# A change to a kernel

A Trainium2 kernel in raw Bass. Each change is traced through the code before it is run; then its result is given, and at the end why.

## The inputs

From the reference program:

~~~python
kernel_name = 'mk_decoder_postln_d1_seqx_r4_e032c2'
~~~

The reference program's inputs, by name, type and shape:

~~~text
x: float32 [4, 1024, 256]
ctx_1024: float32 [4, 154, 256]
L0_attn_Wq: float32 [256, 256]
L0_attn_Wk: float32 [256, 256]
L0_attn_Wv: float32 [256, 256]
L0_attn_Wo: float32 [256, 256]
L0_xattn_Wq: float32 [16, 256, 16]
L0_xattn_bq: float32 [16, 16]
L0_xattn_Wk: float32 [16, 256, 16]
L0_xattn_bk: float32 [16, 16]
L0_xattn_Wv: float32 [16, 256, 16]
L0_xattn_bv: float32 [16, 16]
L0_xattn_Wo: float32 [256, 256]
L0_xattn_bo: float32 [256]
L0_ffn_w_gate: float32 [704, 256]
L0_ffn_w_up: float32 [704, 256]
L0_ffn_w_down: float32 [256, 704]
~~~

## The kernel

This version passes the check below. Parts that the changes do not touch are left out, as marked.

~~~python
import concourse.bass as bass
from concourse import mybir
from contextlib import ExitStack
FP32 = mybir.dt.float32
BF16 = mybir.dt.bfloat16
U32 = mybir.dt.uint32
ALU = mybir.AluOpType
ACT = mybir.ActivationFunctionType
X = mybir.AxisListType.X
BATCH, SEQ, HID = 4, 1024, 256
HEADS, HD = 16, 16
CTX = 154
FF = 704
WINDOW = 256
P = 128
CHUNK = 512
NCHUNK = SEQ // CHUNK
TILES = CHUNK // P
YBANKS = TILES * HID // CHUNK
KT = HID // P
PAIRS = HEADS // 2
GROUPS = HEADS // 4
ROWS = 100
# ... lines 24 to 26 left out
CTXP = 160
CTX2 = CTX - P
BLK = 16
XB, HB = HID // BLK, FF // BLK
FFT = -(-FF // P)
FFR = FF - (FFT - 1) * P
# ... lines 33 to 39 stand in the diff
    def value(self, it, k):
        return it * (self.per * self.unit) + (k * self.unit + 1)
def pass_slots(rows, with_probs, with_rows):
    lag = ROW_LAG if with_probs else 0
    slots = []
    for slot in range(PAIRS + 2 if with_probs else PAIRS):
        r = slot - lag
        units = range(r * rows // PAIRS, (r + 1) * rows // PAIRS) if with_rows and 0 <= r < PAIRS else range(0)
        slots.append((slot if with_probs else None, units))
    return slots
def row_unit(n, cross):
    if cross:
        return n // PAIRS, n % PAIRS, 1
    window, r = n // 12, n % 12
    return (2 * window, 2 * r, 2) if r < 4 else (2 * window + 1, r - 4, 1)
def build_program(nc, t):
    ctx = ExitStack()
    with ctx, nc.allow_non_contiguous_dma(reason="small strided weight loads"):
        def sb(name, shape, dt=FP32):
            return ctx.enter_context(nc.sbuf_tensor(name, shape, dt))
        def pb(name, shape, dt=FP32):
            return ctx.enter_context(nc.psum_tensor(name, shape, dt))
        owned = {"sync": [], "tensor": [], "scalar": [], "vector": [], "gpsimd": []}
        def sig(engine, name, per, unit=1):
            sem = ctx.enter_context(nc.semaphore(name))
            owned[engine].append(sem)
            return Signal(sem, per, unit)
        def scratch(name, shape, dt):
            return nc.dram_tensor(name, shape, dt, kind="Internal").ap()
        x1_d = scratch("x1_d", (BATCH * NCHUNK, CHUNK, HID), FP32)
        x2_d = scratch("x2_d", (BATCH * NCHUNK, CHUNK, HID), FP32)
        q_d = [scratch(f"q_d{c}", (2, HID, CHUNK), BF16) for c in range(NCHUNK)]
        k_d = scratch("k_d", (2, HID, WINDOW), BF16)
        kx_d = scratch("kx_d", (2, HID, CTX), BF16)
# ... lines 74 to 77 left out
        bias_e = sb("bias_e", [3, 3])
        bias3 = sb("bias3", [3, 4, HID], BF16)
        ones3 = sb("ones3", [3, CHUNK], BF16)
# ... lines 81 to 85 left out
        w_f = sb("w_f", [P, 8, KT, HID])
        w_hi = sb("w_hi", [P, 8, KT, HID], BF16)
        w_lo = sb("w_lo", [P, 8, KT, HID], BF16)
        area_f = sb("area_f", [P, 24 * CHUNK])
        area_b = sb("area_b", [P, NCHUNK * PAIRS * CHUNK], BF16)
        def carver(area):
            taken = [0]
            def carve(*dims):
                n = 1
                for d in dims:
                    n *= d
                part = area[:, taken[0]:taken[0] + n]
                taken[0] += n
                assert taken[0] <= area.shape[1]
                if len(dims) == 1:
                    return part
# ... lines 102 to 112 stand in the diff
        o_tok = [carve(TILES, GROUPS, 4, HD) for c in range(NCHUNK)]
        res = [carve(TILES, HID) for c in range(NCHUNK)]
        carve = carver(area_b)
        q_rows = [carve(PAIRS, CHUNK) for c in range(NCHUNK)]
        xT_hi = [sb(f"xT_hi{c}", [P, KT, CHUNK], BF16) for c in range(NCHUNK)]
        xT_lo = [sb(f"xT_lo{c}", [P, KT, CHUNK], BF16) for c in range(NCHUNK)]
        cT_f = sb("cT_f", [P, KT, CTX])
        cT_hi = sb("cT_hi", [P, KT, CTX], BF16)
        cT_lo = sb("cT_lo", [P, KT, CTX], BF16)
        q_hi = [sb(f"q_hi{c}", [P, KT, CHUNK], BF16) for c in range(NCHUNK)]
        q_lo = [sb(f"q_lo{c}", [P, KT, CHUNK], BF16) for c in range(NCHUNK)]
        k_hi = sb("k_hi", [P, KT, WINDOW], BF16)
        k_lo = sb("k_lo", [P, KT, WINDOW], BF16)
        k_rows_m = sb("k_rows_m", [P, PAIRS, 2, WINDOW], BF16)
        k_rows_p = sb("k_rows_p", [P, PAIRS, 2, WINDOW], BF16)
        kx_rows_m = sb("kx_rows_m", [P, PAIRS, 2, CTXP], BF16)
        kx_rows_p = sb("kx_rows_p", [P, PAIRS, 2, CTXP], BF16)
        v_sb = sb("v_sb", [P, 2, HEADS, 32])
        vx_sb = sb("vx_sb", [P, HEADS, 32])
        vx_tmp = sb("vx_tmp", [CTX2, HID])
        vx_blk = sb("vx_blk", [P, GROUPS, P])
        nmax = [sb(f"nmax{c}", [P, TILES, 2, PAIRS]) for c in range(NCHUNK)]
        nm_hi = [sb(f"nm_hi{c}", [HEADS, CHUNK], BF16) for c in range(NCHUNK)]
        nm_lo = [sb(f"nm_lo{c}", [HEADS, CHUNK], BF16) for c in range(NCHUNK)]
        oT_raw = [sb(f"oT_raw{i}", [P, CHUNK]) for i in range(2)]
        rsum = [sb(f"rsum{i}", [P, TILES, 4, 1]) for i in range(2)]
        o_hi = sb("o_hi", [P, KT, CHUNK], BF16)
        o_lo = sb("o_lo", [P, KT, CHUNK], BF16)
# ... lines 141 to 145 left out
        psum = pb("psum", [P, 8, CHUNK])
# ... lines 147 to 150 left out
        wg_f = [sb(f"wg_f{i}", [P, FFT, HID]) for i in range(2)]
        wd_f = sb("wd_f", [P, KT, FF])
        flat_w = w_f[:, :, :, :].rearrange("p a k n -> p (a k n)")
        wq_m = [flat_w[:, 0:FFT * HID], flat_w[:, FFT * HID:2 * FFT * HID], sb("wd_m", [P, KT * FF])[:, :]]
        wq_s = sb("wq_s", [P, 3, FFT * XB])
        wq_r = sb("wq_r", [P, 3, FFT * XB])
        wdT = [sb(f"wdT{part}", [P, FFT, HID], BF16) for part in ("hi", "lo")]
        carve = carver(area_b)
        wgT = [[carve(KT, FF) for part in ("hi", "lo")] for i in range(2)]
        fT_hi, fT_lo = [[carve(KT, P) for i in range(2)] for part in ("hi", "lo")]
        hT_hi, hT_lo = (carve(FFT, P) for part in ("hi", "lo"))
        carve = carver(area_f)
        xf, xr, magic_x, sum_x, xq, resf, yf = [[carve(HID) for i in range(2)] for _ in range(7)]
        magic_h, sum_h, hq = [[carve(FF) for i in range(2)] for _ in range(3)]
        q_x, q_h = ([carve(n) for i in range(2)] for n in (HID, FF))
        xn_x = carve(HID)
        xn_h = [carve(FF) for i in range(2)]
        h_f = carve(FF)
        sg = sb("sg", [P, FF])[:, :]
# ... lines 170 to 177 left out
        shift_f = [sb(f"shift_f{i}", [P, 1]) for i in range(2)]
        wf_loaded = ctx.enter_context(nc.semaphore("wf_loaded"))
        wq_zeroed = ctx.enter_context(nc.semaphore("wq_zeroed"))
        wq_steps = ctx.enter_context(nc.semaphore("wq_steps"))
        wq_pool = ctx.enter_context(nc.semaphore("wq_pool"))
        wt_ps = ctx.enter_context(nc.semaphore("wt_ps"))
# ... lines 184 to 190 stand in the diff
        prepared = ctx.enter_context(nc.semaphore("prepared"))
        class AttentionSignals:
            def __init__(self, ph, cross):
                n, rows = NCHUNK, 32 if cross else 24
                self.rows = rows
                self.x_in = [sig("sync", f"{ph}_x_in{c}", 1, 16) for c in range(n)]
# ... lines 197 to 212 left out
                self.t_ps = sig("tensor", f"{ph}_t_ps", PAIRS * n)
# ... lines 214 to 223 left out
                self.probs = sig("scalar", f"{ph}_probs", PAIRS * n)
# ... lines 225 to 275 left out
        SA, CA, F = AttentionSignals("sa", False), AttentionSignals("ca", True), FfnSignals()
# ... lines 277 to 279 left out
        def weight_fills():
            fills = []
            for i in range(2):
                for k in range(KT):
                    at = 4 * (len(fills) % 2)
                    fills.append((wgT[i][0][:, k, :], wgT[i][1][:, k, :],
                                  psum[:, at:at + 2, :].rearrange("p b n -> p (b n)")[:, 0:FF]))
            for a in range(FFT):
                r = P if a < FFT - 1 else FFR
# ... lines 289 to 302 left out
        block = ctx.enter_context(nc.Block())
        @block.sync
        def _(sp):
            start_at_one(sp, "sync")
            sp.dma_start(ident[:, :], t["ident"]).then_inc(c_loaded, 16)
            sp.dma_start(mask_f[:, :, :], t["masks"]).then_inc(c_loaded, 16)
# ... lines 309 to 322 stand in the diff
                kd = kx_d if cross else k_d
                def chunk_of(dram, c):
                    return dram[bass.ds(it * NCHUNK + c, 1), :, :].rearrange("a (t p) h -> p (a t) h", p=P)
                def load_x(c):
                    if c >= 2:
# ... lines 328 to 341 left out
                def move_q(c):
# ... lines 343 to 345 left out
                    for part, src in enumerate((q_hi[b], q_lo[b])):
                        sp.dma_start(
                            q_d[b][part].rearrange("(k p) n -> p k n", p=P), src[:, :, :]).then_inc(s.q_out[b].sem, 16)
                    sp.wait_ge(s.q_out[b].sem, s.q_out[b].value(it, 2 * (c // 2) + 2))
                    for piece, part in enumerate((0, 0, 1)):
                        sp.dma_start(
                            q_rows[b][32 * piece:32 * piece + 32, :, :],
                            q_d[b][part].rearrange("(g r) n -> r g n", r=32)).then_inc(s.q_in[b].sem, 16)
                def load_k(kr, loaded):
                    for piece, part in enumerate((0, 1, 0)):
                        rows_of = kd[part].rearrange("(g j r) n -> j r g n", j=2, r=HD)
                        for j in range(2):
                            at = 32 * piece + HD * j
                            sp.dma_start(kr[at:at + HD, :, j, 0:nkeys], rows_of[j]).then_inc(loaded.sem, 16)
                def move_k(b):
                    sp.wait_ge(s.k_hi.sem, s.k_hi.value(it, 2 * b + 2))
                    sp.wait_ge(s.k_lo.sem, s.k_lo.value(it, 2 * b + 2))
                    for part, src in enumerate((k_hi, k_lo)):
                        sp.dma_start(
                            kd[part].rearrange("(k p) n -> p k n", p=P), src[:, :, 0:nkeys]).then_inc(s.k_out.sem, 16)
                    sp.wait_ge(s.k_out.sem, s.k_out.value(it, 2 * b + 2))
                    load_k(km, s.km_in)
                def move_v(b):
                    sp.wait_ge(s.v_sb.sem, s.v_sb.value(it, 2 * b + 2))
                    for h in range(4):
                        sp.dma_start(
                            vx_blk[32 * h:32 * h + CTX2, :, 32 * h:32 * h + HD],
                            vx_tmp[:, :].rearrange("p (g h r) -> p g h r", h=4, r=HD)[:, :, h, :]
                            ).then_inc(s.vx_in.sem, 16)
                def move_max(c):
# ... lines 376 to 378 left out
                    for j in range(2):
                        for part, src in enumerate((nm_hi[b], nm_lo[b])):
                            row = 96 + 2 * j + part
                            sp.dma_start(
                                q_rows[b][row:row + 1, :, :],
                                src[PAIRS * j:PAIRS * j + PAIRS, :]).then_inc(s.nm_in[b].sem, 16)
# ... lines 385 to 393 stand in the diff
                    move_max(0)
                    move_q(1)
                    if cross:
                        move_v(0)
                    return
                for c in range(NCHUNK):
                    if stage == STEADY:
                        load_x(c + 2)
                    load_residual(c)
                    if c == 0 or stage == STEADY:
                        move_max(c + 1)
                    if stage == STEADY:
                        if c == 1:
                            sp.wait_ge(s.t_ps.sem, s.t_ps.value(it, NCHUNK * PAIRS))
                            load_k(kp, s.kp_in)
                        move_q(c + 2)
                        if c == 0:
                            move_k(1)
# ... lines 412 to 422 stand in the diff
            attention(CA, BATCH - 1, True, x1_d, x2_d, SA, DRAIN)
            for c in range(NCHUNK):
                sp.wait_ge(CA.y_out[c].sem, CA.y_out[c].value(BATCH - 1, 1))
            def slot(n, par, has, half):
                tile_of = x2_d.rearrange("a (t p) h -> (a t) p h", p=P)
# ... lines 428 to 446 left out
        def _(pe):
            start_at_one(pe, "tensor")
            def split_matmul(out, w3, x3, start, stop):
                n = len(w3)
                for i, ((wh, wl), (xh, xl)) in enumerate(zip(w3, x3)):
# ... lines 452 to 455 left out
            def attention(s, it, cross, stage):
                wq, wk, wv, wo = (CQ, CK, CV, CO) if cross else (SQ, SK, SV, SO)
                nkeys = CTX if cross else WINDOW
                km, kp = (kx_rows_m, kx_rows_p) if cross else (k_rows_m, k_rows_p)
                def weight(slot, k, lo, hi):
                    return (w_hi[:, slot, k, lo:hi], w_lo[:, slot, k, lo:hi])
                def transpose_x(c):
                    x_in = s.x_in[c % 2]
                    pe.wait_ge(x_in.sem, x_in.value(it, c // 2 + 1))
                    for k in range(KT):
# ... lines 466 to 468 left out
                            pe.wait_ge(s.k_lo.sem, s.k_lo.value(it, k + 1))
                        elif cross:
                            pe.wait_ge(SA.res.sem, SA.res.value(BATCH - 1, NCHUNK * YBANKS))
                        for tt in range(TILES):
                            last = nc.tensor.transpose(ps_m[:, k, tt * P:(tt + 1) * P],
# ... lines 474 to 479 stand in the diff
                        last = split_matmul(ps_m[:, m, :],
                                            [weight(wq, k, m * P, (m + 1) * P) for k in range(KT)],
                                            [(xT_hi[c % 2][:, k, :], xT_lo[c % 2][:, k, :]) for k in range(KT)],
                                            True, not cross)
                        if cross:
                            last = nc.tensor.matmul(ps_m[:, m, :], bias3[:, BQ, m * P:(m + 1) * P],
# ... lines 486 to 488 left out
                def project_k(c):
# ... lines 490 to 492 left out
                    for m in range(KT):
# ... lines 494 to 498 left out
                        if cross:
                            last = nc.tensor.matmul(out, bias3[:, BK, m * P:(m + 1) * P],
                                                    ones3[:, 0:nkeys], start=False, stop=True)
                        last.then_inc(s.k_ps.sem, 1)
                def project_v(c):
                    for m in range(2):
# ... lines 505 to 509 left out
                        if cross:
                            last = nc.tensor.matmul(out, ones3[:, 0:b - a], bias3[:, BV, :],
                                                    start=False, stop=True)
                        last.then_inc(s.v_ps.sem, 1)
                def score_rows(c, n):
# ... lines 515 to 524 left out
                    if cross:
                        last = nc.tensor.matmul(ps_r[:, n % 2, 0:2 * CTX].rearrange("p (j n) -> p j n", j=2),
                                                q[0], km[0:96, g0, :, 0:CTX], start=True, stop=True)
# ... lines 528 to 548 left out
                def scores(c, g):
# ... lines 550 to 554 left out
                    pe.wait_ge(s.probs.sem, s.probs.value(it, c * PAIRS + g))
                    q = q_rows[c][0:ROWS, g, :]
                    for j in range(2):
                        if cross:
                            last = nc.tensor.matmul(ps_t[:, j, :], kp[0:ROWS, g, j, 0:P], q, start=True, stop=True)
                        else:
                            nc.tensor.matmul(ps_t[:, j, :], kp[0:ROWS, g, j, 0:P], q, start=True, stop=False)
                            nc.tensor.matmul(ps_t[:, j, :].rearrange("p (w n) -> p w n", w=2)[:, :, 0:P],
                                             identb[:, :], mask_k[:, 0:2, :], start=False, stop=True)
                    if cross:
                        if g % 2:
                            for h in range(4):
                                gg, j = g - 1 + h // 2, h % 2
                                last = nc.tensor.matmul(ps_t[32 * h:32 * h + 32, 2, :],
                                                        kp[0:ROWS, gg, j, P:CTXP], q_rows[c][0:ROWS, gg, :],
                                                        start=True, stop=True)
                    else:
                        late = q.rearrange("p (w n) -> p w n", w=2)[:, :, P:2 * P]
                        for j in range(2):
                            nc.tensor.matmul(ps_t[:, 2, 256 * j:256 * j + 256].rearrange("p (w n) -> p w n", w=2),
                                             kp[0:ROWS, g, j, P:2 * P], late, start=j == 0, stop=False,
# ... lines 576 to 579 left out
                def weigh_values(c, grp):
                    pe.wait_ge(s.probs.sem, s.probs.value(it, c * PAIRS + 2 * grp + 2))
# ... lines 582 to 591 left out
                    if cross:
                        last = nc.tensor.matmul(ps_o[:, :], vx_blk[:, grp, :], pr[1][:, 2, :],
# ... lines 594 to 602 left out
                def transpose_out(c, grp):
# ... lines 604 to 608 left out
                    elif stage == STEADY:
# ... lines 610 to 624 left out
                def project_out(c):
                    for tt in range(TILES):
# ... lines 627 to 630 left out
                        cols = slice(tt * P, (tt + 1) * P)
                        last = split_matmul(out, [(o_hi[:, k, cols], o_lo[:, k, cols]) for k in range(KT)],
                                            [weight(wo, k, 0, HID) for k in range(KT)], True, not cross)
                        if cross:
                            last = nc.tensor.matmul(out, ones3[:, 0:P], bias3[:, BO, :], start=False, stop=True)
                        last.then_inc(s.y_ps.sem, 1)
                def passes(c_probs, c_rows):
                    for g, units in pass_slots(s.rows, c_probs is not None, c_rows is not None):
                        if g is not None and g < PAIRS:
# ... lines 640 to 646 left out
                if stage == FILL:
# ... lines 648 to 656 left out
                for c in range(NCHUNK):
                    more = c == 0 or stage == STEADY
# ... lines 659 to 661 left out
                    if stage == STEADY:
                        transpose_x(c + 2)
                    transpose_heads(c)
                    if stage == STEADY:
                        project_q(c + 2)
                    project_out(c)
                    if stage == STEADY and c == 0:
# ... lines 669 to 675 stand in the diff
            attention(SA, BATCH - 1, False, DRAIN)
            attention(CA, 0, True, FILL)
            with pe.Fori(0, BATCH - 1) as it:
                attention(CA, it, True, STEADY)
            attention(CA, BATCH - 1, True, DRAIN)
            pe.wait_ge(wq_pool, 3 * 3)
            pe.wait_ge(CA.res.sem, CA.res.value(BATCH - 1, NCHUNK * YBANKS))
            pe_fills = 0
            for i in range(2):
                for k in range(KT):
# ... lines 686 to 688 left out
                    for a in range(FFT):
                        rows_ = P if a < FFT - 1 else FFR
                        last = nc.tensor.transpose(region[:, a * P:a * P + rows_],
                                                   wg_f[i][0:rows_, a, k * P:(k + 1) * P], ident[0:rows_, 0:rows_])
                    last.then_inc(wt_ps, 1)
                    pe_fills += 1
            for a in range(FFT):
                cols = P if a < FFT - 1 else FFR
# ... lines 697 to 699 left out
                for m in range(KT):
                    last = nc.tensor.transpose(region[0:cols, m * P:(m + 1) * P],
                                               wd_f[:, m, a * P:a * P + cols], ident[:, :])
# ... lines 703 to 705 left out
            def slot(n, par, has, half):
                if has(-4):
# ... lines 708 to 710 left out
                    for a in range(FFT):
                        cols = P if a < FFT - 1 else FFR
# ... lines 713 to 715 left out
                if has(0):
                    pe.wait_ge(F.fx_hi.sem, F.fx_hi.value(n, 1))
                    pe.wait_ge(F.fx_lo.sem, F.fx_lo.value(n, 1))
                    for i, (bank, used, done) in enumerate(((ps_g, F.silu, F.g_ps), (ps_u, F.h, F.u_ps))):
                        if has(-1):
                            pe.wait_ge(used.sem, used.value(n - 1, 1))
                        for half_ in range(2):
                            cols = slice(half_ * HALF, (half_ + 1) * HALF)
# ... lines 724 to 736 left out
                if has(-4):
# ... lines 738 to 740 left out
                        pe.wait_ge(F.fres.sem, F.fres.value(n - 5, 1))
                    tiles = [(a, P if a < FFT - 1 else FFR) for a in range(FFT)]
                    split_matmul(ps_y[:, 0:HID], [(hT_hi[0:r, a, :], hT_lo[0:r, a, :]) for a, r in tiles],
                                 [(wdT[0][0:r, a, :], wdT[1][0:r, a, :]) for a, r in tiles],
                                 True, True).then_inc(F.y_ps.sem, 1)
            ffn_slots(pe, slot)
# ... lines 747 to 754 stand in the diff
                    nc.scalar.copy(xT_hi[c % 2][:, :, :], ps_m[:, :, :]).then_inc(s.x_hi.sem, 1)
                def hi_ctx(c):
                    act.wait_ge(s.ctx_in.sem, s.ctx_in.value(it, c // 2 + 1))
                    nc.scalar.copy(cT_hi[:, :, :], cT_f[:, :, :]).then_inc(s.ctx_hi.sem, 1)
                def hi_q(c):
# ... lines 760 to 762 left out
                def hi_k(c):
                    nkeys = CTX if cross else WINDOW
                    for m in range(KT):
                        act.wait_ge(s.k_ps.sem, s.k_ps.value(it, 2 * (c // 2) + m + 1))
                        nc.scalar.copy(k_hi[:, m, 0:nkeys], ps_m[:, m, 0:nkeys]).then_inc(s.k_hi.sem, 1)
                def values(c):
                    for m in range(2):
                        act.wait_ge(s.v_ps.sem, s.v_ps.value(it, 2 * (c // 2) + m + 1))
                        heads = ps_m[:, m, 0:HID].rearrange("p (h r) -> p h r", r=HD)
                        if not cross:
                            nc.scalar.copy(v_sb[:, m, :, 0:HD], heads).then_inc(s.v_sb.sem, 1)
                        elif m == 0:
                            nc.scalar.copy(vx_sb[:, :, 0:HD], heads).then_inc(s.v_sb.sem, 1)
                        else:
                            nc.scalar.copy(vx_tmp[:, :], ps_m[0:CTX2, 1, 0:HID]).then_inc(s.v_sb.sem, 1)
                def hi_max(c):
                    act.wait_ge(s.nm_ps.sem, s.nm_ps.value(it, c + 1))
                    nc.scalar.copy(nm_hi[c % 2][:, :], ps_o[0:HEADS, :]).then_inc(s.nm_hi.sem, 1)
                def exps(c, g):
                    act.wait_ge(s.t_ps.sem, s.t_ps.value(it, c * PAIRS + g + 1))
# ... lines 783 to 786 left out
                def raw_out(c, grp):
                    act.wait_ge(s.o_ps.sem, s.o_ps.value(it, c * GROUPS + grp + 1))
                    act.wait_ge(s.ot_ps.sem, s.ot_ps.value(it, max(0, c * GROUPS + grp - 1)))
                    nc.scalar.copy(oT_raw[grp % 2][:, :], ps_o[:, :]).then_inc(s.o_raw.sem, 1)
                def hi_heads(c):
                    for k in range(KT):
# ... lines 793 to 795 left out
                        nc.scalar.copy(o_hi[:, k, :], ps_t[:, k, :]).then_inc(s.o_hi.sem, 1)
                def passes(c_probs):
                    for g in range(PAIRS + 2):
                        if g < PAIRS:
# ... lines 800 to 802 left out
                if stage == FILL:
# ... lines 804 to 813 left out
                for c in range(NCHUNK):
                    passes(c)
                    if c == 0 or stage == STEADY:
                        hi_max(c + 1)
                    if stage == STEADY:
                        hi_x(c + 2)
                    hi_heads(c)
                    if stage == STEADY:
                        if cross and c == 0:
                            hi_ctx(c + 2)
                        hi_q(c + 2)
                        if c == 0:
# ... lines 826 to 833 stand in the diff
            attention(CA, 0, True, FILL)
            with act.Fori(0, BATCH - 1) as it:
                attention(CA, it, True, STEADY)
            attention(CA, BATCH - 1, True, DRAIN)
            for f, (hi, _, bank) in enumerate(weight_fills()):
                act.wait_ge(wt_ps, f + 1)
                nc.scalar.copy(hi, bank).then_inc(wt_hi, 1)
            def magic_of(n, done, norm, magic):
                nc.scalar.activation(magic[:, :], norm[:, :], ACT.Abs).then_inc(done.sem, 1)
                act.wait_ge(done.sem, done.value(n, 1))
                nc.scalar.activation(magic[:, :], magic[:, :], ACT.Relu, bias=m_low[:, :], scale=MAGIC
                                     ).then_inc(done.sem, 1)
                act.wait_ge(done.sem, done.value(n, 2))
                nc.scalar.activation(magic[:, :], magic[:, :], ACT.Identity, bias=m_back[:, :], scale=1.0
                                     ).then_inc(done.sem, 1)
            def slot(n, par, has, half):
                if has(-4):
                    act.wait_ge(F.ht_ps.sem, F.ht_ps.value(n - 4, 1))
                    nc.scalar.copy(hT_hi[:, :, :], ps_h[:, 0:FFT * P].rearrange("p (a n) -> p a n", n=P)
# ... lines 853 to 862 left out
                if has(1):
                    act.wait_ge(F.xt_ps.sem, F.xt_ps.value(n + 1, 1))
                    nc.scalar.copy(fT_hi[1 - par][:, :, :], ps_x[:, 0:HID].rearrange("p (k n) -> p k n", k=KT)
# ... lines 866 to 869 left out
                if has(-5):
# ... lines 871 to 874 left out
                    nc.scalar.activation(yf[1 - par][:, :], resf[1 - par][:, :], ACT.Identity, bias=shift_f[1 - par][:, :],
                                         scale=rstd_f[1 - par][:, :]).then_inc(F.y.sem, 1)
            ffn_slots(act, slot)
        @block.vector
        def _(dve):
            start_at_one(dve, "vector")
            steps = [0]
            def link(ins):
                steps[0] += 1
                ins.then_inc(prep_dve, 1)
                dve.wait_ge(prep_dve, steps[0])
            nc.vector.memset(ones3[:, :], 1.0)
            nc.vector.memset(pow_c[:, :], -0.5)
            nc.vector.memset(minus1[:, :], -1.0)
            nc.vector.memset(m_low[:, :], -1.5 * MAGIC)
            nc.vector.memset(m_back[:, :], 1.5 * MAGIC)
            dve.wait_ge(c_loaded, 80)
# ... lines 892 to 919 stand in the diff
                link(nc.vector.tensor_scalar(wq_s[:, i, 0:nb], wq_s[:, i, 0:nb], 1.0 / 6.0, 1e-12,
                                             ALU.mult, ALU.max))
                link(nc.vector.reciprocal(wq_r[:, i, 0:nb], wq_s[:, i, 0:nb]))
                link(nc.vector.tensor_tensor(blocks, blocks,
                                             wq_r[:, i, 0:nb].unsqueeze(2).to_broadcast([P, nb, BLK]), ALU.mult))
                magic = wq_m[i]
                flat = w[:, :, :].rearrange("p a k -> p (a k)")
# ... lines 927 to 932 stand in the diff
                    nc.vector.tensor_tensor(xT_lo[c % 2][:, :, :], ps_m[:, :, :], xT_hi[c % 2][:, :, :],
                                                             ALU.subtract).then_inc(s.x_lo.sem, 1)
                def lo_q(c):
                    for m in range(KT):
                        dve.wait_ge(s.q_hi.sem, s.q_hi.value(it, 2 * c + m + 1))
                        nc.vector.scalar_tensor_tensor(
                            q_lo[c % 2][:, m, :], ps_m[:, m, :], 0.25, q_hi[c % 2][:, m, :], ALU.mult, ALU.subtract).then_inc(s.q_lo.sem, 1)
                def lo_k(c):
                    nkeys = CTX if cross else WINDOW
                    for m in range(KT):
                        dve.wait_ge(s.k_hi.sem, s.k_hi.value(it, 2 * (c // 2) + m + 1))
                        nc.vector.tensor_tensor(
                            k_lo[:, m, 0:nkeys], ps_m[:, m, 0:nkeys], k_hi[:, m, 0:nkeys], ALU.subtract).then_inc(s.k_lo.sem, 1)
                def maxima(c, n):
                    dve.wait_ge(s.row_ps.sem, s.row_ps.value(it, c * s.rows + n + 1))
                    tt, g0, np_ = row_unit(n, cross)
                    width = 2 * CTX if cross else CHUNK
# ... lines 950 to 952 left out
                def lo_max(c):
                    dve.wait_ge(s.nm_hi.sem, s.nm_hi.value(it, c + 1))
                    nc.vector.tensor_tensor(nm_lo[c % 2][:, :], ps_o[0:HEADS, :], nm_hi[c % 2][:, :],
                                                              ALU.subtract).then_inc(s.nm_lo.sem, 1)
                def normalise(c, grp):
                    dve.wait_ge(s.ot_ps.sem, s.ot_ps.value(it, c * GROUPS + grp + 1))
                    heads = ps_m[:, grp % 2, :].rearrange("p (t h r) -> p t h r", t=TILES, h=4)
                    nc.vector.reciprocal(rsum[grp % 2][:, :, :, :], heads[:, :, :, HD:HD + 1]).then_inc(s.o_rsum.sem, 1)
                    dve.wait_ge(s.o_rsum.sem, s.o_rsum.value(it, c * GROUPS + grp + 1))
                    nc.vector.tensor_tensor(
                        o_tok[c][:, :, grp, :, :], heads[:, :, :, 0:HD],
                        rsum[grp % 2][:, :, :, :].to_broadcast([P, TILES, 4, HD]), ALU.mult).then_inc(s.o_tok.sem, 1)
                def lo_heads(c):
                    for k in range(KT):
                        dve.wait_ge(s.o_hi.sem, s.o_hi.value(it, c * KT + k + 1))
                        nc.vector.tensor_tensor(o_lo[:, k, :], ps_t[:, k, :], o_hi[:, k, :],
                                                                 ALU.subtract).then_inc(s.o_lo.sem, 1)
                def layer_norm(c):
                    dve.wait_ge(s.r_in[c].sem, s.r_in[c].value(it, 1))
                    for i in range(YBANKS):
                        dve.wait_ge(s.y_ps.sem, s.y_ps.value(it, c * TILES + 2 * i + 2))
                        pair = res[c][:, 2 * i:2 * i + 2, :]
                        nc.vector.tensor_tensor(pair, ps_r[:, i, :].rearrange("p (t n) -> p t n", t=2), pair,
                                                ALU.add).then_inc(s.res.sem, 1)
# ... lines 977 to 985 left out
                    nc.vector.tensor_scalar(var_eps[:, :], meanvar[:, :, 1], EPS, None, ALU.add).then_inc(s.var.sem, 1)
                    dve.wait_ge(s.rstd.sem, s.rstd.value(it, c + 1))
                    for tt in range(TILES):
                        last = nc.vector.tensor_scalar(res[c][:, tt, :], res[c][:, tt, :], meanvar[:, tt, 0:1],
                                                       rstd[:, tt:tt + 1], ALU.subtract, ALU.mult)
# ... lines 991 to 997 left out
                def lo_ctx(c):
                    dve.wait_ge(s.ctx_hi.sem, s.ctx_hi.value(it, c // 2 + 1))
                    nc.vector.tensor_tensor(cT_lo[:, :, :], cT_f[:, :, :], cT_hi[:, :, :],
                                            ALU.subtract).then_inc(s.ctx_lo.sem, 1)
                if stage == FILL:
                    lo_x(0)
                    if cross:
# ... lines 1005 to 1010 stand in the diff
                    lo_q(1)
                    return
                for c in range(NCHUNK):
                    more = c == 0 or stage == STEADY
                    passes(c, c + 1 if more else None)
                    if more:
                        lo_max(c + 1)
                    if stage == STEADY:
                        lo_x(c + 2)
                    lo_heads(c)
                    if stage == STEADY:
                        if cross and c == 0:
                            lo_ctx(c + 2)
                        lo_q(c + 2)
                        if c == 0:
# ... lines 1026 to 1031 stand in the diff
            attention(CA, 0, True, FILL)
            with dve.Fori(0, BATCH - 1) as it:
                attention(CA, it, True, STEADY)
            attention(CA, BATCH - 1, True, DRAIN)
            for f, (hi, lo, bank) in enumerate(weight_fills()):
                dve.wait_ge(wt_hi, f + 1)
                nc.vector.tensor_tensor(lo, bank, hi, ALU.subtract).then_inc(wt_lo, 1)
            def block_scales(n, steps, blocked, amax, scale, rec):
# ... lines 1040 to 1042 left out
                nc.vector.tensor_scalar(scale[:, :, :], amax[:, :, :], 1.0 / 6.0, 1e-12,
                                        ALU.mult, ALU.max).then_inc(steps.sem, 1)
                dve.wait_ge(steps.sem, steps.value(n, 2))
                nc.vector.reciprocal(rec[:, :, :], scale[:, :, :]).then_inc(steps.sem, 1)
            def slot(n, par, has, half):
                if has(-1):
# ... lines 1049 to 1052 left out
                    nc.vector.tensor_tensor(h_f[:, :].rearrange("p (b n) -> p b n", b=2), ps_u[:, :, 0:HALF],
                                            sg[:, :].rearrange("p (b n) -> p b n", b=2), ALU.mult
                                            ).then_inc(F.h.sem, 1)
                if has(-4):
                    dve.wait_ge(F.h_hi.sem, F.h_hi.value(n - 4, 1))
                    nc.vector.tensor_tensor(hT_lo[:, :, :], ps_h[:, 0:FFT * P].rearrange("p (a n) -> p a n", n=P),
                                            hT_hi[:, :, :], ALU.subtract).then_inc(F.h_lo.sem, 1)
                if has(2):
# ... lines 1061 to 1065 left out
                    block_scales(n + 2, F.x_steps, xf[par][:, :].rearrange("p (b n) -> p b n", n=BLK),
                                 amax_x, scale_x[par], rec_x)
                if has(-5):
# ... lines 1069 to 1072 left out
                    nc.vector.tensor_tensor(resf[1 - par][:, :], ps_y[:, 0:HID], xr[1 - par][:, :], ALU.add
# ... lines 1074 to 1080 left out
                    nc.vector.tensor_scalar(ve_f[1 - par][:, :], mv_f[1 - par][:, 1:2], EPS, None, ALU.add
                                            ).then_inc(F.fvar.sem, 1)
                if has(-2):
# ... lines 1084 to 1086 left out
                    nc.vector.tensor_tensor(sum_h[par][:, :], xn_h[par][:, :], magic_h[par][:, :], ALU.add
                                            ).then_inc(F.h_sum.sem, 1)
                if has(-1):
# ... lines 1090 to 1092 left out
                    blocked = h_f[:, :].rearrange("p (b n) -> p b n", n=BLK)
                    block_scales(n - 1, F.h_steps, blocked, amax_h, scale_h[1 - par], rec_h)
                    dve.wait_ge(F.h_steps.sem, F.h_steps.value(n - 1, 3))
                    nc.vector.tensor_tensor(xn_h[1 - par][:, :].rearrange("p (b n) -> p b n", n=BLK), blocked,
                                            rec_h[:, :, :].to_broadcast([P, HB, BLK]), ALU.mult
                                            ).then_inc(F.h_steps.sem, 1)
                if has(1):
                    dve.wait_ge(F.fx_hi.sem, F.fx_hi.value(n + 1, 1))
                    nc.vector.tensor_tensor(fT_lo[1 - par][:, :, :],
                                            ps_x[:, 0:HID].rearrange("p (k n) -> p k n", k=KT),
                                            fT_hi[1 - par][:, :, :], ALU.subtract).then_inc(F.fx_lo.sem, 1)
            ffn_slots(dve, slot)
        @block.gpsimd
        def _(pool):
            start_at_one(pool, "gpsimd")
            for w in wg_f:
                last = nc.gpsimd.memset(w[:, FFT - 1, :], 0.0)
            last.then_inc(wq_zeroed, 1)
            for rows_ in (k_rows_m, k_rows_p, kx_rows_m):
                nc.gpsimd.memset(rows_[:, :, :, :], 0.0)
            nc.gpsimd.memset(kx_rows_p[:, :, :, :], 0.0).then_inc(prep_pool, 1)
            nc.gpsimd.memset(v_sb[:, :, :, :], 0.0)
            nc.gpsimd.memset(vx_sb[:, :, :], 0.0)
            nc.gpsimd.memset(vx_blk[:, :, :], 0.0).then_inc(prep_pool, 1)
            pool.wait_ge(prep_pool, 2)
            nc.gpsimd.memset(v_sb[:, :, :, HD:HD + 1], 1.0)
            nc.gpsimd.memset(vx_sb[:, :, HD:HD + 1], 1.0).then_inc(prep_pool, 1)
            def attention(s, it):
                for c in range(NCHUNK):
                    pool.wait_ge(s.var.sem, s.var.value(it, c + 1))
                    nc.gpsimd.tensor_tensor(rstd[:, :], var_eps[:, :], pow_c[:, :], ALU.pow).then_inc(s.rstd.sem, 1)
            done = 0
            def pool_step(ins):
                nonlocal done
# ... lines 1127 to 1145 stand in the diff
                nc.gpsimd.tensor_tensor(q[:, :], summed[:, :], magic[:, :], ALU.subtract).then_inc(q4.sem, 1)
                pool.wait_ge(q4.sem, q4.value(n, 1))
                nc.gpsimd.tensor_tensor(
                    out[:, :].rearrange("p (b n) -> p b n", n=BLK), q[:, :].rearrange("p (b n) -> p b n", n=BLK),
                    scale[:, :, :].to_broadcast([P, scale.shape[1], BLK]), ALU.mult).then_inc(quant.sem, 1)
            def slot(n, par, has, half):
                if has(2):
                    pool.wait_ge(F.x_steps.sem, F.x_steps.value(n + 2, 3))
                    nc.gpsimd.tensor_tensor(
                        xn_x[:, :].rearrange("p (b n) -> p b n", n=BLK),
                        xf[par][:, :].rearrange("p (b n) -> p b n", n=BLK),
                        rec_x[:, :, :].to_broadcast([P, XB, BLK]), ALU.mult).then_inc(F.x_norm.sem, 1)
                if has(-5):
                    pool.wait_ge(F.fvar.sem, F.fvar.value(n - 5, 1))
                    nc.gpsimd.tensor_tensor(nmean_f[1 - par][:, :], mv_f[1 - par][:, 0:1], minus1[:, :], ALU.mult)
# ... lines 1161 to 1163 left out
                    nc.gpsimd.tensor_tensor(shift_f[1 - par][:, :], nmean_f[1 - par][:, :], rstd_f[1 - par][:, :], ALU.mult
# ... lines 1165 to 1170 left out
                if has(2):
# ... lines 1172 to 1174 left out
                    nc.gpsimd.tensor_tensor(sum_x[par][:, :], xn_x[:, :], magic_x[par][:, :], ALU.add
# ... lines 1176 to 1179 left out
def kernel(x, ctx_1024, L0_attn_Wq, L0_attn_Wk, L0_attn_Wv, L0_attn_Wo, L0_xattn_Wq, L0_xattn_bq, L0_xattn_Wk,
# ... lines 1181 to 1191 left out
    sel = np.zeros((4, 2, WINDOW))
    sel[0:2, 0] = 1.0
    sel[2:4, 1] = 1.0
    arrays = {
        "x": np.asarray(x).reshape(BATCH * NCHUNK, CHUNK, HID),
        "ctxT": np.asarray(ctx_1024).transpose(0, 2, 1),
        "weights": np.stack([rows(np.asarray(w).T) for w in (L0_attn_Wq, L0_attn_Wk, L0_attn_Wv, L0_attn_Wo)]
# ... lines 1199 to 1202 left out
        "w_gate": L0_ffn_w_gate, "w_up": L0_ffn_w_up, "w_down": L0_ffn_w_down,
# ... lines 1204 to 1210 left out
    for name, a in arrays.items():
        a = np.ascontiguousarray(a)
        given[f"in_{name}"] = a
        tensors[name] = nc.dram_tensor(f"in_{name}", a.shape, mybir.dt.from_np(a.dtype), kind="ExternalInput").ap()
    tensors["out"] = nc.dram_tensor("out_0", (BATCH * NCHUNK, CHUNK, HID), FP32, kind="ExternalOutput").ap()
# ... lines 1216 to 1218 left out
~~~

## The check

Each version is built for the chip and then run in the instruction-level simulator with its race detector on. The run must end, and the outputs must be finite and agree with the reference within bounds. A version can fail by a data race, a semaphore race, a deadlock, NaN or inf, wrong values, a read of memory that it has not written, or a refusal by the build. The simulator fills memory that was never written with NaN and refuses most reads of bytes that still belong to an earlier tile.

## Change 1, to the kernel above

~~~diff
--- before.py
+++ after.py
@@ -33,7 +33,7 @@
 HALF = FF // 2
 NT = BATCH * SEQ // P
 ROW_LAG = 2
-FILL, STEADY, DRAIN = range(3)
+LOAD, FILL, STEADY, DRAIN = range(4)
 class Signal:
     def __init__(self, sem, per, unit=1):
         self.sem, self.per, self.unit = sem, per, unit
@@ -102,11 +102,12 @@
                 names = "abcd"[:len(dims)]
                 return part.rearrange(f"p ({' '.join(names)}) -> p {' '.join(names)}", **dict(zip(names, dims)))
             return carve
-        bias_f = carver(area_f[0:3, :])(4, HID)
-        bias_r = carver(area_f[0:3, 4 * HID:])(4, HID)
-        sel_f = carver(area_f[:, 8 * HID:])(2, WINDOW)
-        mask_f = carver(area_f[:, 8 * HID + 2 * WINDOW:])(2, P)
-        bias_p = carver(area_b[0:3, :])(2, 4, HID)
+        prep_f = area_f[:, 9 * P * 8:]
+        bias_f = carver(prep_f[0:3, :])(4, HID)
+        bias_r = carver(prep_f[0:3, 4 * HID:])(4, HID)
+        sel_f = carver(prep_f[:, 8 * HID:])(2, WINDOW)
+        mask_f = carver(prep_f[:, 8 * HID + 2 * WINDOW:])(2, P)
+        bias_p = carver(area_b[0:3, PAIRS * CHUNK:])(2, 4, HID)
         carve = carver(area_f)
         xtok = [carve(TILES, HID) for c in range(NCHUNK)]
         probs = [carve(3, CHUNK) for i in range(4)]
@@ -184,7 +185,7 @@
         wt_hi = ctx.enter_context(nc.semaphore("wt_hi"))
         wt_lo = ctx.enter_context(nc.semaphore("wt_lo"))
         c_loaded = ctx.enter_context(nc.semaphore("c_loaded"))
-        w_loaded = ctx.enter_context(nc.semaphore("w_loaded"))
+        w_loaded = [ctx.enter_context(nc.semaphore(f"w_loaded_{ph}")) for ph in ("sa", "ca")]
         w_hi_made = ctx.enter_context(nc.semaphore("w_hi_made"))
         prep_dve = ctx.enter_context(nc.semaphore("prep_dve"))
         prep_pool = ctx.enter_context(nc.semaphore("prep_pool"))
@@ -309,14 +310,6 @@
             sp.dma_start(sel_f[96:ROWS, :, :], t["sel"]).then_inc(c_loaded, 16)
             sp.dma_start(bias_f[:, :, :], t["biases"]).then_inc(c_loaded, 16)
             sp.dma_start(bias_e[:, :], t["eye3"]).then_inc(c_loaded, 16)
-            sp.dma_start(w_f[:, :, :, :], t["weights"]).then_inc(w_loaded, 16)
-            sp.wait_ge(wq_zeroed, 1)
-            for i, name in enumerate(("w_gate", "w_up")):
-                full = (FFT - 1) * P
-                sp.dma_start(wg_f[i][:, 0:FFT - 1, :],
-                             t[name][0:full, :].rearrange("(a p) k -> p a k", p=P)).then_inc(wf_loaded, 16)
-                sp.dma_start(wg_f[i][0:FFR, FFT - 1, :], t[name][full:FF, :]).then_inc(wf_loaded, 16)
-            sp.dma_start(wd_f[:, :, :], t["w_down"].rearrange("(a p) k -> p a k", p=P)).then_inc(wf_loaded, 16)
             def attention(s, it, cross, x_d, y_d, before, stage):
                 km, kp = (kx_rows_m, kx_rows_p) if cross else (k_rows_m, k_rows_p)
                 nkeys = CTX if cross else WINDOW
@@ -385,9 +378,11 @@
                 def store(c):
                     sp.wait_ge(s.y.sem, s.y.value(it, c + 1))
                     sp.dma_start(chunk_of(y_d, c), res[c][:, :, :]).then_inc(s.y_out[c].sem, 16)
-                if stage == FILL:
+                if stage == LOAD:
                     load_x(0)
                     load_x(1)
+                    return
+                if stage == FILL:
                     move_q(0)
                     move_k(0)
                     load_k(kp, s.kp_in)
@@ -412,11 +407,22 @@
                         elif cross:
                             move_v(1)
                     store(c)
-            sp.wait_ge(prepared, 1)
+            attention(SA, 0, False, t["x"], x1_d, None, LOAD)
+            for i, part in enumerate((slice(0, 4), slice(4, 8))):
+                sp.dma_start(w_f[:, part, :, :], t["weights"][:, part, :, :]).then_inc(w_loaded[i], 16)
+            sp.wait_ge(wq_zeroed, 1)
+            for i, name in enumerate(("w_gate", "w_up")):
+                full = (FFT - 1) * P
+                sp.dma_start(wg_f[i][:, 0:FFT - 1, :],
+                             t[name][0:full, :].rearrange("(a p) k -> p a k", p=P)).then_inc(wf_loaded, 16)
+                sp.dma_start(wg_f[i][0:FFR, FFT - 1, :], t[name][full:FF, :]).then_inc(wf_loaded, 16)
+            sp.dma_start(wd_f[:, :, :], t["w_down"].rearrange("(a p) k -> p a k", p=P)).then_inc(wf_loaded, 16)
+            sp.wait_ge(prep_pool, 3)
             attention(SA, 0, False, t["x"], x1_d, None, FILL)
             with sp.Fori(0, BATCH - 1) as it:
                 attention(SA, it, False, t["x"], x1_d, None, STEADY)
             attention(SA, BATCH - 1, False, t["x"], x1_d, None, DRAIN)
+            attention(CA, 0, True, x1_d, x2_d, SA, LOAD)
             attention(CA, 0, True, x1_d, x2_d, SA, FILL)
             with sp.Fori(0, BATCH - 1) as it:
                 attention(CA, it, True, x1_d, x2_d, SA, STEADY)
@@ -474,6 +480,8 @@
                                                        xtok[c % 2][:, tt, k * P:(k + 1) * P], ident[:, :])
                     last.then_inc(s.xt_ps.sem, 1)
                 def project_q(c):
+                    if stage == FILL and c == 0:
+                        pe.wait_ge(prepared, 2 if cross else 1)
                     pe.wait_ge(s.x_hi.sem, s.x_hi.value(it, c + 1))
                     pe.wait_ge(s.x_lo.sem, s.x_lo.value(it, c + 1))
                     for m in range(KT):
@@ -669,7 +677,7 @@
                         project_k(c + 2)
                     elif stage == STEADY:
                         project_v(c + 2)
-            pe.wait_ge(prepared, 1)
+            pe.wait_ge(c_loaded, 80)
             attention(SA, 0, False, FILL)
             with pe.Fori(0, BATCH - 1) as it:
                 attention(SA, it, False, STEADY)
@@ -747,8 +755,8 @@
         @block.scalar
         def _(act):
             start_at_one(act, "scalar")
-            act.wait_ge(w_loaded, 16)
-            nc.scalar.copy(w_hi[:, :, :, :], w_f[:, :, :, :]).then_inc(w_hi_made, 1)
+            act.wait_ge(w_loaded[0], 16)
+            nc.scalar.copy(w_hi[:, 0:4, :, :], w_f[:, 0:4, :, :]).then_inc(w_hi_made, 1)
             def attention(s, it, cross, stage):
                 def hi_x(c):
                     act.wait_ge(s.xt_ps.sem, s.xt_ps.value(it, c + 1))
@@ -826,8 +834,10 @@
                             hi_k(c + 2)
                         else:
                             values(c + 2)
-            act.wait_ge(prepared, 1)
+            act.wait_ge(prep_pool, 3)
             attention(SA, 0, False, FILL)
+            act.wait_ge(w_loaded[1], 16)
+            nc.scalar.copy(w_hi[:, 4:8, :, :], w_f[:, 4:8, :, :]).then_inc(w_hi_made, 1)
             with act.Fori(0, BATCH - 1) as it:
                 attention(SA, it, False, STEADY)
             attention(SA, BATCH - 1, False, DRAIN)
@@ -892,28 +902,10 @@
             nc.vector.tensor_copy(identb[:, :], ident[:, :])
             nc.vector.tensor_copy(mask_q[:, :, :], mask_f[:, 0:1, :].to_broadcast([P, 4, P]))
             nc.vector.tensor_copy(mask_k[:, :, :], mask_f[:, 1:2, :].to_broadcast([P, 4, P]))
-            dve.wait_ge(prep_pool, 1)
-            for g in range(PAIRS):
-                nc.vector.tensor_copy(k_rows_p[96:ROWS, g, :, :], sel_f[96:ROWS, :, :])
-                nc.vector.tensor_copy(kx_rows_p[96:ROWS, g, :, 0:CTX], sel_f[96:ROWS, :, 0:CTX])
-            link(nc.vector.tensor_copy(bias_p[:, 0], bias_f[:, :, :]))
-            link(nc.vector.tensor_tensor(bias_r[:, :, :], bias_f[:, :, :], bias_p[:, 0], ALU.subtract))
-            link(nc.vector.tensor_copy(bias_p[:, 1], bias_r[:, :, :]))
-            link(nc.vector.tensor_tensor(bias_r[:, :, :], bias_r[:, :, :], bias_p[:, 1], ALU.subtract))
-            link(nc.vector.tensor_scalar(bias_r[:, :, :], bias_r[:, :, :], bias_e[:, 2:3], None, ALU.mult))
-            for part in (1, 0):
-                out = bias3 if part == 0 else bias_r
-                link(nc.vector.scalar_tensor_tensor(out[:, :, :], bias_p[:, part], bias_e[:, part:part + 1],
-                                                    bias_r[:, :, :], ALU.mult, ALU.add))
-            dve.wait_ge(prep_pool, 3)
-            for h in range(4):
-                nc.vector.memset(vx_blk[32 * h:32 * h + CTX2, :, 32 * h + HD:32 * h + HD + 1], 1.0)
             dve.wait_ge(w_hi_made, 1)
-            nc.vector.tensor_tensor(w_lo[:, :, :, :], w_f[:, :, :, :], w_hi[:, :, :, :],
+            nc.vector.tensor_tensor(w_lo[:, 0:4, :, :], w_f[:, 0:4, :, :], w_hi[:, 0:4, :, :],
                                     ALU.subtract).then_inc(prepared, 1)
-            dve.wait_ge(prepared, 1)
-            dve.wait_ge(wf_loaded, 5 * 16)
-            for i, w in enumerate((wg_f[0], wg_f[1], wd_f)):
+            def weight_scales(i, w):
                 blocks = w[:, :, :].rearrange("p a (b n) -> p (a b) n", n=BLK)
                 nb = blocks.shape[1]
                 link(nc.vector.tensor_reduce(wq_s[:, i, 0:nb], blocks, X, ALU.max, apply_absolute_value=True))
@@ -927,6 +919,25 @@
                 link(nc.vector.tensor_scalar(magic.bitcast(U32), flat.bitcast(U32), 0x7F800000, 0x00400000,
                                              ALU.bitwise_and, ALU.bitwise_or))
                 nc.vector.tensor_scalar(magic, magic, 1.5, MAGIC, ALU.max, ALU.mult).then_inc(wq_steps, 1)
+            def beside_first_fill():
+                dve.wait_ge(prep_pool, 3)
+                for rows_, n in ((k_rows_p, WINDOW), (kx_rows_p, CTX)):
+                    nc.vector.tensor_copy(rows_[96:ROWS, :, :, 0:n],
+                                          sel_f[96:ROWS, :, 0:n].unsqueeze(1).to_broadcast([4, PAIRS, 2, n]))
+                for h in range(4):
+                    nc.vector.memset(vx_blk[32 * h:32 * h + CTX2, :, 32 * h + HD:32 * h + HD + 1], 1.0)
+                link(nc.vector.tensor_copy(bias_p[:, 0], bias_f[:, :, :]))
+                link(nc.vector.tensor_tensor(bias_r[:, :, :], bias_f[:, :, :], bias_p[:, 0], ALU.subtract))
+                link(nc.vector.tensor_copy(bias_p[:, 1], bias_r[:, :, :]))
+                link(nc.vector.tensor_tensor(bias_r[:, :, :], bias_r[:, :, :], bias_p[:, 1], ALU.subtract))
+                link(nc.vector.tensor_scalar(bias_r[:, :, :], bias_r[:, :, :], bias_e[:, 2:3], None, ALU.mult))
+                for part in (1, 0):
+                    out = bias3 if part == 0 else bias_r
+                    link(nc.vector.scalar_tensor_tensor(out[:, :, :], bias_p[:, part], bias_e[:, part:part + 1],
+                                                        bias_r[:, :, :], ALU.mult, ALU.add))
+            def beside_second_fill():
+                for i, w in ((1, wg_f[1]), (2, wd_f)):
+                    weight_scales(i, w)
             def attention(s, it, cross, stage):
                 def lo_x(c):
                     dve.wait_ge(s.x_hi.sem, s.x_hi.value(it, c + 1))
@@ -1005,6 +1016,10 @@
                         lo_ctx(0)
                     lo_q(0)
                     lo_k(0)
+                    if cross:
+                        beside_second_fill()
+                    else:
+                        beside_first_fill()
                     passes(None, 0)
                     lo_max(0)
                     lo_x(1)
@@ -1026,6 +1041,12 @@
                             lo_k(c + 2)
                     layer_norm(c)
             attention(SA, 0, False, FILL)
+            dve.wait_ge(w_hi_made, 2)
+            nc.vector.tensor_tensor(w_lo[:, 4:8, :, :], w_f[:, 4:8, :, :], w_hi[:, 4:8, :, :],
+                                    ALU.subtract).then_inc(prepared, 1)
+            dve.wait_ge(prepared, 2)
+            dve.wait_ge(wf_loaded, 5 * 16)
+            weight_scales(0, wg_f[0])
             with dve.Fori(0, BATCH - 1) as it:
                 attention(SA, it, False, STEADY)
             attention(SA, BATCH - 1, False, DRAIN)
@@ -1127,19 +1148,21 @@
                 done += 1
                 ins.then_inc(wq_pool, 1)
                 pool.wait_ge(wq_pool, done)
-            for i, w in enumerate((wg_f[0], wg_f[1], wd_f)):
+            def round_weight(i, w):
                 pool.wait_ge(wq_steps, i + 1)
                 blocks = w[:, :, :].rearrange("p a (b n) -> p (a b) n", n=BLK)
                 flat = w[:, :, :].rearrange("p a k -> p (a k)")
                 nb = blocks.shape[1]
                 magic = wq_m[i]
-                shape = [P, nb, BLK]
-                scale = wq_s[:, i, 0:nb].unsqueeze(2).to_broadcast(shape)
+                scale = wq_s[:, i, 0:nb].unsqueeze(2).to_broadcast([P, nb, BLK])
                 pool_step(nc.gpsimd.tensor_tensor(flat, flat, magic, ALU.add))
                 pool_step(nc.gpsimd.tensor_tensor(flat, flat, magic, ALU.subtract))
                 pool_step(nc.gpsimd.tensor_tensor(blocks, blocks, scale, ALU.mult))
+            round_weight(0, wg_f[0])
             with pool.Fori(0, BATCH) as it:
                 attention(SA, it)
+            round_weight(1, wg_f[1])
+            round_weight(2, wd_f)
             with pool.Fori(0, BATCH) as it:
                 attention(CA, it)
             def requantised(n, q4, quant, out, q, summed, magic, scale):
~~~

### Trace

1. Hunks in order.
 - A LOAD stage is added.
 - `bias_f`, `bias_r`, `sel_f`, `mask_f` move to `prep_f` (area_f from column 9216), and `bias_p` moves to area_b from column 4096.
 - `w_loaded` becomes two semaphores.
 - Sync drops its early weight loads and `load_x` leaves FILL. LOAD, half-weight loads, FFN loads and `prep_pool >= 3` precede SA FILL. CA gets LOAD.
 - PE waits `c_loaded` 80 at the top and `prepared` inside `project_q`.
 - Scalar splits the `w_hi` copy and waits `prep_pool`.
 - Vector splits `w_lo` and moves the constants into `beside_first_fill`. `weight_scales` runs three times, at two places.
 - GpSimd spreads `round_weight` around the SA loop.

2. Layout of area_f, 24*512 = 12288 columns. `xtok` takes 2*1024, 0..2048. `probs` takes 4*1536, to 8192. `o_tok[0]` is 8192..9216, `o_tok[1]` 9216..10240, `res[0]` 10240..11264, `res[1]` 11264..12288. `prep_f` starts at 9*128*8 = 9216: `bias_f` 9216..10240, `bias_r` 10240..11264, `sel_f` 11264..11776, `mask_f` 11776..12032. It all fits. The early `load_x(0)` and `load_x(1)` write only 0..2048, clear of every constant.

3. Can the residual DMA into `res[0]` destroy `bias_r`, or `res[1]` destroy `sel_f`? Sync reaches `load_residual` only in STEADY, after `move_max(0)` and `move_q(1)` in FILL. Those send `nm_lo[0]` and `q_lo[1]`, written by Vector in `lo_max(0)` and `lo_q(1)`, both after `beside_first_fill`. The printed waits inside `move_max` and `move_q` are left out, but both helpers are unchanged. Within the Vector chain each bias step is closed by `link`, and the `sel_f` reads precede it on a strict FIFO engine. `mask_f` is read before the first `w_lo`. `bias_f` lies under `o_tok[1]`, which Vector itself writes in `normalise(1)`, long after the links. Ordered.

4. `bias_p` covers area_b 4096..6144, partitions 0 to 2, inside `q_rows[1]` (4096..8192). `q_rows[0]` ends at 4096, so `move_q(0)`, which can run beside the bias work, does not touch it. `move_q(1)` comes after `move_max(0)` in Sync's order, so after the bias chain. The choice of offset closes this one.

5. Weights. `w_f` has 512 columns per slot: slots 0:4 are 0..2048, slots 4:8 are 2048..4096. Scalar copies the first half after `w_loaded[0] >= 16`, one DMA on that semaphore, so 16 is the full count. Vector waits `w_hi_made` 1, writes `w_lo[:, 0:4]` and raises `prepared` to 1. After SA FILL, `w_hi_made` 2 leads to `prepared` 2. PE needs 1 for SA and 2 for CA at FILL, c == 0. The stack puts the self-attention weights first. Vector's `lo_q(0)` precedes `lo_k(0)`, matching a PE order in which `project_q(0)` precedes `project_k(0)`; the exact PE FILL lines are left out.

6. Does the magic scratch overwrite weights still needed? FFT = 6, so `wq_m[0]` is flat 0..1536 and `wq_m[1]` 1536..3072, which crosses into slots 4 and 5. `weight_scales(0, ...)` runs after `dve.wait_ge(prepared, 2)`, when both halves have been read by Scalar and Vector. `weight_scales(1, ...)` runs in CA FILL, later still. PE reads only `w_hi` and `w_lo`. No overlap in time.

7. What did PE lose by giving up the top `prepared` wait? `transpose_x` reads `ident`, covered by `c_loaded` 80 = five DMAs of 16, and `xtok`, covered by `x_in`. `identb`, `mask_q`, `mask_k` and `ones3` are written by Vector before the `w_lo` that raises `prepared` to 1, and PE waits for that in `project_q(0)`. `bias3` is completed in SA FILL, before `prepared` 2, which CA's `project_q(0)` needs.

8. Selector rows 96..99 of `k_rows_p` are now written beside FILL. `scores` reads `kp[0:ROWS]` first in STEADY together with max rows placed by `move_max(0)`; those maxima follow the selector copy on Vector, and `passes` needs them. The chain is Vector `nm_lo`, Sync, `nm_in`, PE. `load_k` writes partitions 0..95 only. The copy's access pattern is [4, 8, 2, n] against a source with step 0 on the second dim: partition plus three free dims, the same rank as the `rsum` broadcast in `normalise`, starting at partition 96 on both sides. Legal.

9. GpSimd zeroing: `k_rows_*`, `v_sb`, `vx_sb`, `vx_blk` are done at `prep_pool` 3. Sync waits for it before `load_k` and `move_v`, Scalar before `values`, and Vector before its selector and `vx_blk` ones. The ones go to column 32h+16 while `move_v` fills 32h..32h+15; disjoint. `pow_c` is read by GpSimd only after `wq_steps` 1, which follows its memset on Vector.

10. Does the split rounding form a cycle? GpSimd waits `wq_steps` 1 before its SA loop; Vector raises it after SA FILL, needing `w_hi_made` 2 and `wf_loaded` 80. Scalar makes the former after its own FILL. Sync issues the five FFN loads before FILL, after `wq_zeroed`, GpSimd's first signal. Vector's SA STEADY wants `rstd`, reachable after `round_weight(0)`. After the SA loop GpSimd waits 2 and 3; Vector supplies both in CA FILL without needing `rstd`. PE's `wq_pool` 9 is then met by 3*3 steps. No cycle.

11. `link` counts: `steps[0]` rises once per traced call, and every call site (two prologue helpers, one between FILL and the loop) is outside `Fori`. Counts match the increments. The FFN blocks: wd has 2*44 = 88 of the 96 slots in `wq_s`.

12. CA LOAD stands directly before CA FILL in Sync, so its `load_x` order is the old one.

13. Nothing found fails. The riskiest access is the reuse of `res[0]` and `q_rows[1]` under the bias constants, closed by Sync's `move_max(0)` standing before both DMAs and depending on `lo_max(0)`. The remaining doubt lies in the left-out waits and PE FILL order. The forecast is a pass.

Verdict before the run: it passes the check (chance of passing: 85 in 100).

### Result

The version passed the check.

## Why change 1 passed

A near version failed with a semaphore race:

~~~text
SemaphoreRace: Activation (I-4057) waits for semaphore $108 w_loaded >= 16, which can be met by SP (I-99) (incremented it to 16) and also by SP (I-100) (incremented it to 32): on hardware the wait may pass after either.
~~~

From that version to this one:

~~~diff
--- before.py
+++ after.py
@@ -186,5 +186,5 @@
         wt_lo = ctx.enter_context(nc.semaphore("wt_lo"))
         c_loaded = ctx.enter_context(nc.semaphore("c_loaded"))
-        w_loaded = ctx.enter_context(nc.semaphore("w_loaded"))
+        w_loaded = [ctx.enter_context(nc.semaphore(f"w_loaded_{ph}")) for ph in ("sa", "ca")]
         w_hi_made = ctx.enter_context(nc.semaphore("w_hi_made"))
         prep_dve = ctx.enter_context(nc.semaphore("prep_dve"))
@@ -409,6 +409,6 @@
                     store(c)
             attention(SA, 0, False, t["x"], x1_d, None, LOAD)
-            for part in (slice(0, 4), slice(4, 8)):
-                sp.dma_start(w_f[:, part, :, :], t["weights"][:, part, :, :]).then_inc(w_loaded, 16)
+            for i, part in enumerate((slice(0, 4), slice(4, 8))):
+                sp.dma_start(w_f[:, part, :, :], t["weights"][:, part, :, :]).then_inc(w_loaded[i], 16)
             sp.wait_ge(wq_zeroed, 1)
             for i, name in enumerate(("w_gate", "w_up")):
@@ -756,5 +756,5 @@
         def _(act):
             start_at_one(act, "scalar")
-            act.wait_ge(w_loaded, 16)
+            act.wait_ge(w_loaded[0], 16)
             nc.scalar.copy(w_hi[:, 0:4, :, :], w_f[:, 0:4, :, :]).then_inc(w_hi_made, 1)
             def attention(s, it, cross, stage):
@@ -837,5 +837,5 @@
             act.wait_ge(prep_pool, 3)
             attention(SA, 0, False, FILL)
-            act.wait_ge(w_loaded, 32)
+            act.wait_ge(w_loaded[1], 16)
             nc.scalar.copy(w_hi[:, 4:8, :, :], w_f[:, 4:8, :, :]).then_inc(w_hi_made, 1)
             with act.Fori(0, BATCH - 1) as it:
~~~

The easiest place to break is the split weight load. Sync issues two DMAs into `w_f` back to back, and Scalar copies slots `0:4` while the second may still be in flight. The near version put both on one `w_loaded`. Its message says the wait `w_loaded >= 16` can be met by SP (I-99) or by SP (I-100), so it does not show that slots 0 to 3 have landed.

The passing version creates one semaphore for each of ("sa", "ca"), increments with `.then_inc(w_loaded[i], 16)`, and waits `w_loaded[0], 16` and later `w_loaded[1], 16`. Each semaphore has exactly one DMA, so 16 means that half is complete.

The rule comes from the message. The Trainium skill's DMA page agrees: engines finish independently, and two DMAs in flight on one semaphore can fill each other's count. `c_loaded` may be shared by five DMAs because its waiters ask for the total of 80. `w_hi_made` and `prepared` may be shared because one compute engine raises each in its own order.

The moved constants also hold: `load_residual` and `move_q(1)` follow `move_max(0)`, which sends `nm_lo`, written after `beside_first_fill`.

On a chip. No chip run of this version is shown, and a pass in the simulator leaves that open.

The trace in hindsight. The forecast was right. Step 5 decided the semaphore risk with "one DMA on that semaphore, so 16 is the full count"; it said so for `w_loaded[0]` only, and the same holds for `w_loaded[1]`. Step 3 is false in "only in STEADY": `load_residual(c)` stands unguarded in the chunk loop, so DRAIN reaches it as well; the first call still follows FILL, and the closure stands. Steps 3, 4 and 8 rested on left-out waits in `move_max` and `move_q`, and step 5 on left-out PE FILL lines; the pass settles those doubts for the simulator. Step 13 named the reuse of the constants' bytes as riskiest, while the near run failed at the split load.

To carry over. When one DMA is split into two that are in flight together and a consumer waits for the first part, check that each part has its own semaphore; a shared one is sound only for a wait on the full total, or where the second part's increment is ordered after the wait or after the increments that the wait counts.
